# A change to a kernel

A Trainium2 kernel in raw Bass. Each change is traced through the code before it is run; then its result is given, and at the end why.

## The inputs

The reference program's inputs, by name, type and shape:

~~~text
x: float32 [3125, 64]
src: int32 [100000]
dst: int32 [100000]
edge_attr_64: float32 [100000, 64]
edge_type_8: int32 [100000]
edge_weight: float32 [100000]
L0_gnn_W0: float32 [64, 64]
L0_gnn_b0: float32 [64]
L0_gnn_a0: float32 [1, 128]
L0_gnn_ab0: float32 [1]
L0_gnn_W1: float32 [64, 64]
L0_gnn_b1: float32 [64]
L0_gnn_a1: float32 [1, 128]
L0_gnn_ab1: float32 [1]
L0_gnn_W2: float32 [64, 64]
L0_gnn_b2: float32 [64]
L0_gnn_a2: float32 [1, 128]
L0_gnn_ab2: float32 [1]
L1_gnn_u: float32 [16, 64]
L1_gnn_W1a: float32 [128, 128]
L1_gnn_b1a: float32 [128]
L1_gnn_W1b: float32 [128, 64]
L1_gnn_b1b: float32 [64]
L1_gnn_W2a: float32 [192, 128]
L1_gnn_b2a: float32 [128]
L1_gnn_W2b: float32 [128, 64]
L1_gnn_b2b: float32 [64]
L2_gnn_weight: float32 [8, 64, 64]
L2_gnn_self_loop_w: float32 [64, 64]
L3_gnn_W1p: float32 [128, 64]
L3_gnn_b1p: float32 [128]
L3_gnn_W1n: float32 [128, 64]
L3_gnn_b1n: float32 [128]
L3_gnn_W2p: float32 [64, 128]
L3_gnn_b2p: float32 [64]
L3_gnn_W2n: float32 [64, 128]
L3_gnn_b2n: float32 [64]
~~~

## The kernel

This version passes the check below. Parts that the changes do not touch are left out, as marked.

~~~python
import concourse.bass as bass
from concourse import mybir
from contextlib import ExitStack, contextmanager
FP32 = mybir.dt.float32
FP16 = mybir.dt.float16
BF16 = mybir.dt.bfloat16
UINT8 = mybir.dt.uint8
INT32 = mybir.dt.int32
INT16 = mybir.dt.int16
ALU = mybir.AluOpType
ACT = mybir.ActivationFunctionType
AX = mybir.AxisListType
P = 128
N = 3125
# ... lines 15 to 29 left out
SLOTS = 3
# ... lines 31 to 37 left out
FIELD = H + 3
# ... lines 39 to 97 left out
    def sem(name):
        held.append(nc.alloc_semaphore(f"{tag}_{name}"))
        return held[-1]
# ... lines 101 to 105 left out
        self.eng, self.sem, self.n = eng, sem, 0
# ... lines 107 to 336 left out
        total, before = sb("total", [P, 1]), sb("before", [P, 2])
# ... lines 338 to 531 left out
        sem = ctx.enter_context(semaphores(nc, "bc"))
# ... lines 533 to 765 left out
def attention_layer(k, layer, att):
# ... lines 767 to 769 left out
    with ExitStack() as ctx, semaphores(nc, tag) as sem:
# ... lines 771 to 787 left out
        sums = k.psum_cols(0, D + 1, N)
# ... lines 789 to 796 left out
        with nc.Block() as block:
# ... lines 798 to 830 left out
            def _(dve):
# ... lines 832 to 895 left out
                if last_layer:
                    v.tensor_copy(sums_t[:, 0:TAKE], sums[:, 0:TAKE]).then_inc(sums_taken, 1)
                else:
                    v.tensor_scalar(sums_t[:, 0:TAKE], sums[:, 0:TAKE], floor[:, :], 0.0, ALU.add, ALU.max)\
                        .then_inc(sums_taken, 1)
                for b in range(0, NT, PER_BANK):
                    dve.wait_ge(turned, b // PER_BANK + 1)
                    n = min(PER_BANK, NT - b)
                    v.tensor_copy(k.acc[0:TN, b:b + n, 0:RESULT],
                                  k.psum[0:TN, b // PER_BANK, 0:n * RESULT].rearrange("p (t c) -> p t c", c=RESULT))
            @block.scalar
            def _(act):
                def exponentials(s, c):
                    act.wait_ge(topped, s * NQ + c + 1)
                    cols = chunk[c]
                    nc.scalar.activation(tops[:, cols], tops[:, cols], ACT.Exp, bias=s_low[:, s:s + 1])\
                        .then_inc(raised, 1)
                nc.scalar.preload_act_table(ACT.Exp)
                for s in range(NT):
                    for c in range(NQ):
                        exponentials(s, c)
                act.wait_ge(used, NT * NQ + NQ)
                if last_layer:
                    nc.scalar.activation(sums_t[:, TAKE:], sums[:, TAKE:], ACT.Copy).then_inc(sums_taken_act, 1)
                else:
                    act.wait_ge(w_ready, 1)
                    nc.scalar.activation(sums_t[:, TAKE:], sums[:, TAKE:], ACT.Relu, bias=floor[:, 0:1])\
                        .then_inc(sums_taken_act, 1)
            @block.gpsimd
            def _(pool):
                for _ in range(MOVED_SEARCH + len(MOVED_DENSE[layer])):
                    staged.scatter(pool)
                if last_layer:
                    staged.finish(pool)
            @block.tensor
            def _(pe):
                pe.wait_ge(shift_step, 1)
                nc.tensor.transpose(k.psum[0:2 * NGROUP, 7, 0:P], shifts[:, :], k.ident[:, :]).then_inc(shift_step, 1)
                def add_up(s, c):
                    pe.wait_ge(masked, s * NQ + c + 1 + NQ)
                    for a in range(CUTS[c], CUTS[c + 1], BANK):
                        b = min(a + BANK, N)
                        last = nc.tensor.matmul(sums[:, a:b], k.z[:, s, 0:D + 1], probs[:, a:b], start=s == 0, stop=True,
                                                skip_group_check=True)
                    last.then_inc(used, 1)
                if layer:
                    pe.wait_ge(z_ready, 1)
                for s in range(NT):
                    for c in range(NQ):
                        add_up(s, c)
                pe.wait_ge(sums_taken, 1)
                if not last_layer:
                    pe.wait_ge(w_ready, 1)
                for t in range(NT):
                    at = (t % PER_BANK) * RESULT
                    to, tile = k.psum[0:TN, t // PER_BANK, at:at + RESULT], sums_t[:, t * TN:(t + 1) * TN]
                    if t == TAKE // TN:
                        pe.wait_ge(sums_taken_act, 1)
                    if last_layer:
                        last = nc.tensor.transpose(to, tile, k.ident[0:D + 1, 0:D + 1])
                    else:
                        last = nc.tensor.matmul(to, tile, w_next[:, :], start=True, stop=True)
                    if t % PER_BANK == PER_BANK - 1 or t == NT - 1:
                        last.then_inc(turned, 1)
def over_columns(a, count):
    return a.unsqueeze(2).broadcast_to([a.shape[0], a.shape[1], count])
def over_tiles(a, tiles):
    return a.unsqueeze(1).broadcast_to([a.shape[0], tiles, a.shape[1]])
def piece_row(c, every):
    i = c % NT
    return i if every else i // NB * LOOKED_UP + i % NB // 2
def edge_pass(k, tag, kind, pieces, table, width, cols):
    nc = k.nc
    LOADS, READ_AHEAD = 5, 3
    SPELL_AHEAD, LOOK_AHEAD = 6, 3
    ROW_SLOTS, DST_SLOTS, MSG_SLOTS, SUM_SLOTS = 8, 4, 4, 3
    edges, relations = kind == "edges", kind == "relations"
    HOT_SLOTS = 3 if relations else 8
    KEY_ROWS, KEY_AHEAD, HOT_AHEAD = 4, 6, 5
    SPELL_AHEAD = 8 if relations else SPELL_AHEAD
    KEY_BANKS = 2 if edges or relations else 0
    LOOKUPS = [c for c in range(NCHUNK) if by_lookup(c) or not relations]
    FETCHES = [c for c in range(NCHUNK) if c not in LOOKUPS]
    LOOKUP_NO = {c: n for n, c in enumerate(LOOKUPS)}
# ... lines 980 to 985 stand in the diff
        described, spelled, hot_made, looked_up = sem("described"), sem("spelled"), sem("hot_made"), sem("looked_up")
        key_taken, rows_taken, msg_made, dst_made = sem("key_taken"), sem("rows_taken"), sem("msg_made"), sem("dst_made")
        added, evacuated, step = sem("added"), sem("evacuated"), sem("step")
        rec_in = [sem(f"rec_in{y}") for y in range(LOADS)]
        rows_in = [sem(f"rows_in{y}") for y in range(ROW_SLOTS)]
# ... lines 991 to 996 stand in the diff
        if edges:
            rec = sb("rec", [P, LOADS, FILL * SLOTS, REC])
            sums = sb("sums", [P, SUM_SLOTS, SLOTS, FIELD])
            square = sb("square", [P, 2, SLOTS * P])
        if relations:
            rows = sb("rows", [P, ROW_SLOTS, SLOTS, width])
            key_rows = sb("key_rows", [P, KEY_ROWS, SLOTS * P], FP16)
            hot_src = sb("hot_src", [P, HOT_SLOTS, RELS, SLOTS * P], BF16)
            hot_dst16 = sb("hot_dst16", [P, DST_SLOTS, SLOTS, BIN_ROWS], BF16)
            msg = sb("msg", [P, MSG_SLOTS, SLOTS, 3 * D], BF16)
        else:
            hot_src = sb("hot_src", [P, HOT_SLOTS, SLOTS * P], BF16)
            msg = sb("msg", [P, MSG_SLOTS, SLOTS, cols])
        if kind == "near":
            factor = sb("factor", [P, MSG_SLOTS, SLOTS, 2])
        left_rec, left_f = sb("left_rec", [P, REC]), sb("left_f", [P, 1])
        left_no = sb("left_no", [P, 1], INT32)
        left_row, left_out = sb("left_row", [P, width]), sb("left_out", [P, FIELD])
        left_dst = k.big
        wide = 2 * D if relations else cols
        totals = sb("totals", [BIN_ROWS, 2, SLOTS, wide])
        placed = [sem("placed0"), sem("placed1")]
        bins_of = lambda j: range(j * SLOTS, (j + 1) * SLOTS)
        def parts_placed(y, triples):
            return 16 * sum(len(bin_parts(b)) for j in range(y, triples, 2) for b in bins_of(j))
        def key_bank(n):
            return k.psum[:, n % KEY_BANKS, 0:SLOTS * P]
        def row_bank(n):
            if relations:
                return k.psum[:, 2 + 2 * (n % 2):4 + 2 * (n % 2), :]
            return k.psum[:, KEY_BANKS + n % ROW_BANKS, 0:SLOTS * found].rearrange("p (s c) -> p s c", c=found)
        def sum_bank(j):
            return k.psum[0:BIN_ROWS, 6 + j % 2, 0:SLOTS * wide].rearrange("p (w c) -> p w c", c=wide)
        with nc.Block() as block:
            @block.sync
            def _(sp):
                def place(j):
                    sp.wait_ge(evacuated, j + 1)
                    for b in bins_of(j):
                        for m, rows_now, tile, at in bin_parts(b):
                            sp.dma_start(k.acc[at:at + rows_now, tile, 0:wide],
                                         totals[m:m + rows_now, j % 2, b % SLOTS, :]).then_inc(placed[j % 2], 16)
                def store_hot(b):
                    for c in range(b * FILL, (b + 1) * FILL):
                        if looks_up(c):
                            n = LOOKUP_NO[c]
                            sp.wait_ge(hot_made, n + 1)
                            sp.dma_start(k.hot_rows[n, :, :], hot_src[:, n % HOT_SLOTS, :]).then_inc(hot_io[n % HOT_SLOTS], 16)
                placed_to = 0
                if edges:
                    for b in range(NCHUNK // FILL):
                        if b >= LOADS:
                            sp.wait_ge(rows_taken, (b - LOADS + 1) * FILL)
                        done = b * FILL - (LOADS + 1) * FILL
                        if done >= NT and done % NT == 0:
                            place(done // NT - 1)
                            placed_to = done // NT
                        first = b * FILL * SLOTS * P
                        source = k.slots[first:first + FILL * SLOTS * P, :]
                        sp.dma_start(rec[:, b % LOADS, :, :].rearrange("p (c s) f -> p c (s f)", s=SLOTS),
                                     source.rearrange("(c p s) f -> p c (s f)", p=P, s=SLOTS)).then_inc(rec_in[b % LOADS], 16)
                        if b >= LOADS - 1:
                            store_hot(b - LOADS + 1)
                    for b in range(NCHUNK // FILL - LOADS + 1, NCHUNK // FILL):
                        store_hot(b)
                    for y in range(HOT_SLOTS):
                        sp.wait_ge(hot_io[y], 16 * len(range(y, len(LOOKUPS), HOT_SLOTS)))
                elif not relations:
                    for n in range(len(LOOKUPS)):
                        if n >= HOT_SLOTS:
                            sp.wait_ge(looked_up, n - HOT_SLOTS + 1)
                        done = n - HOT_SLOTS - LOOK_AHEAD - 3
                        if done >= NT and done % NT == 0:
                            place(done // NT - 1)
                            placed_to = done // NT
                        sp.dma_start(hot_src[:, n % HOT_SLOTS, :], k.hot_rows[n, :, :]).then_inc(hot_io[n % HOT_SLOTS], 16)
                for j in range(placed_to, NTRIPLE):
                    place(j)
                left_count = sp.value_load(k.left_tiles[0:1, 0:1], min_val=1, max_val=EPAD // P)
                with sp.Fori(0, left_count) as i:
                    sp.wait_ge(left_free, i + 1)
                    sp.sem_inc(fence, 1)
                    sp.dma_start(left_rec[:, :], k.slots[bass.ds(i * P + LEFT, P), :]).then_inc(left_in, 16)
            @block.gpsimd
            def _(pool):
                for n, c in enumerate(FETCHES):
                    if n >= ROW_SLOTS:
                        pool.wait_ge(added, FETCHES[n - ROW_SLOTS] + 1)
                    for s in range(SLOTS):
                        at = c * SLOTS + s
                        pool.indirect_dma_start(rows[:, n % ROW_SLOTS, s, 0:width], None, table,
                                                bass.IndirectOffsetOnAxis(k.slot_rel[:, at:at + 1], 0))\
                            .then_inc(rows_in[n % ROW_SLOTS], 16)
                left_count = pool.value_load(k.left_tiles[0:1, 0:1], min_val=1, max_val=EPAD // P)
                with pool.Fori(0, left_count) as i:
                    pool.wait_ge(left_idx, i + 1)
                    pool.sem_inc(fence, 1)
                    pool.indirect_dma_start(left_row[:, :], None, table,
                                            bass.IndirectOffsetOnAxis(left_no[:, 0:1], 0)).then_inc(left_rows, 16)
            @block.vector
            def _(dve):
                v, chain = nc.vector, Chain(dve, step)
                def describe(b):
                    got = rec[:, b % LOADS, :, :]
                    at = slice(b * FILL * SLOTS, (b + 1) * FILL * SLOTS)
                    i, triple = b * FILL % NT, b * FILL // NT
                    from_bin = k.bin_first[:, triple * SLOTS:(triple + 1) * SLOTS].unsqueeze(1).broadcast_to([P, FILL, SLOTS])
                    by_chunk = lambda a: a.rearrange("p (t s) -> p t s", s=SLOTS)
                    dve.wait_ge(rec_in[b % LOADS], 16 * (b // LOADS + 1))
                    first = k.tile_first[:, i:i + FILL, :].rearrange("p t s -> p (t s)")
                    v.tensor_tensor(by_chunk(k.slot_dst[:, at]), by_chunk(got[:, :, H + 4]), from_bin, ALU.subtract)
                    v.tensor_copy(k.slot_w[:, at, :], got[:, :, H + 1:H + 3])
                    v.scalar_tensor_tensor(k.slot_rel[:, at], got[:, :, H + 3], float(RELS), got[:, :, H + 5],
                                           ALU.mult, ALU.add)
                    chain.link(v.tensor_tensor(k.slot_lo[:, at], got[:, :, H + 3], first, ALU.subtract))
                    v.scalar_tensor_tensor(k.slot_key[:, at], got[:, :, H + 5], float(P), k.slot_lo[:, at],
                                           ALU.mult, ALU.add).then_inc(described, 1)
                def hot_source(c):
                    n = LOOKUP_NO[c]
                    dve.wait_ge(key_taken, n + 1)
                    if n >= HOT_SLOTS:
                        dve.wait_ge(looked_up, n - HOT_SLOTS + 1)
                    for rel in range(RELS):
                        last = v.tensor_scalar(hot_src[:, n % HOT_SLOTS, rel, :], key_rows[:, n % KEY_ROWS, :],
                                               k.lane[:, rel:rel + 1], None, ALU.is_equal)
                    last.then_inc(hot_made, 1)
                def hot_target(c):
                    if c >= DST_SLOTS:
                        dve.wait_ge(added, c - DST_SLOTS + 1)
                    to = hot_dst16 if relations and looks_up(c) else hot_dst
                    shape = [P, SLOTS, BIN_ROWS]
                    v.tensor_tensor(to[:, c % DST_SLOTS, :, :], k.bin_lane[:, :].unsqueeze(1).broadcast_to(shape),
                                    slots(k.slot_dst, c).unsqueeze(2).broadcast_to(shape), ALU.is_equal)\
                        .then_inc(dst_made, 1)
                def weigh(c):
                    got = looked(c)
                    if c >= MSG_SLOTS:
                        dve.wait_ge(rows_taken, c - MSG_SLOTS + 1)
                    v.tensor_tensor(factor[:, c % MSG_SLOTS, :, :], got[:, :, D:D + 2], slots(k.slot_w, c), ALU.mult)\
                        .then_inc(weighed, 1)
                def looked(c):
                    dve.wait_ge(looked_up, LOOKUP_NO[c] + 1)
                    return row_bank(LOOKUP_NO[c])
                def message(c):
# ... lines 1141 to 1147 stand in the diff
                        return
                    if c >= MSG_SLOTS:
                        dve.wait_ge(added, c - MSG_SLOTS + 1)
                    to = msg[:, c % MSG_SLOTS, :, :].rearrange("p s (a f) -> p s a f", a=2)
                    if kind == "near":
                        by = factor[:, c % MSG_SLOTS, :, :]
                        dve.wait_ge(weighed, c + 1)
                        x = got[:, :, 0:D].unsqueeze(2).broadcast_to([P, SLOTS, 2, D])
                    else:
# ... lines 1157 to 1162 stand in the diff
                if relations:
                    for c in range(HOT_AHEAD):
                        if looks_up(c):
                            hot_source(c)
                if kind == "near":
                    weigh(0)
                for c in range(NCHUNK):
                    if edges and c % FILL == 0 and c // FILL + READ_AHEAD < NCHUNK // FILL:
                        describe(c // FILL + READ_AHEAD)
                    if relations and c + HOT_AHEAD < NCHUNK and looks_up(c + HOT_AHEAD):
                        hot_source(c + HOT_AHEAD)
                    hot_target(c)
                    if kind == "near" and c + 1 < NCHUNK:
# ... lines 1176 to 1181 stand in the diff
                    dve.wait_ge(placed[y], parts_placed(y, NTRIPLE))
                if relations:
                    chain.link(v.tensor_tensor(k.acc[:, :, 0:D], k.acc[:, :, 0:D], k.acc[:, :, D:2 * D], ALU.add))
                left_count = dve.value_load(k.left_tiles[0:1, 0:1], min_val=1, max_val=EPAD // P)
                with dve.Fori(0, left_count) as i:
                    dve.wait_ge(left_in, i * 16 + 16)
                    dve.sem_inc(fence, 1)
                    if relations:
                        v.scalar_tensor_tensor(left_no[:, :], left_rec[:, H + 3:H + 4], float(RELS),
                                               left_rec[:, H + 5:H + 6], ALU.mult, ALU.add).then_inc(left_idx, 1)
                    else:
                        v.tensor_copy(left_no[:, :], left_rec[:, H + 3:H + 4]).then_inc(left_idx, 1)
                    v.tensor_scalar(left_dst[:, :, :], k.all_rows[:, :, :], left_rec[:, H + 4:H + 5], None, ALU.is_equal)\
                        .then_inc(left_hot, 1)
                    dve.wait_ge(left_rows, i * 16 + 16)
                    dve.sem_inc(fence, 1)
                    if edges:
                        v.tensor_copy(left_out[:, H:FIELD], left_rec[:, H:FIELD])
                        v.tensor_tensor(left_out[:, 0:H], left_row[:, :], left_rec[:, 0:H], ALU.add).then_inc(left_step, 1)
                        dve.wait_ge(left_step, i * 2 + 1)
                        v.tensor_scalar(left_out[:, 0:H], left_out[:, 0:H], 0.0, None, ALU.max).then_inc(left_step, 1)
                        dve.wait_ge(left_step, i * 2 + 2)
                    elif relations:
                        v.tensor_copy(left_out[:, 0:D], left_row[:, :]).then_inc(left_step, 1)
                        dve.wait_ge(left_step, i + 1)
                    elif kind == "near":
                        v.tensor_tensor(left_out[:, H:H + 2], left_row[:, D:D + 2], left_rec[:, H + 1:H + 3], ALU.mult)\
                            .then_inc(left_step, 1)
                        dve.wait_ge(left_step, i * 2 + 1)
                        v.tensor_scalar(left_out[:, 0:D], left_row[:, 0:D], left_out[:, H:H + 1], None, ALU.mult)
                        v.tensor_scalar(left_out[:, D:2 * D], left_row[:, 0:D], left_out[:, H + 1:H + 2], None, ALU.mult)\
                            .then_inc(left_step, 1)
                        dve.wait_ge(left_step, i * 2 + 2)
                    else:
                        v.tensor_scalar(left_out[:, 0:D], left_row[:, 0:D], left_rec[:, H + 1:H + 2], None, ALU.mult)
                        v.tensor_scalar(left_out[:, D:2 * D], left_row[:, D:2 * D], left_rec[:, H + 2:H + 3], None, ALU.mult)\
                            .then_inc(left_step, 1)
                        dve.wait_ge(left_step, i + 1)
                    dve.sem_inc(left_msg, 1)
                    dve.wait_ge(left_sum, i + 1)
                    dve.sem_inc(fence, 1)
                    to, main = k.acc, D if relations else H
                    for b in range(0, NT, 4):
                        n = min(4, NT - b)
                        bank = k.psum[:, b // 4, :].rearrange("p (t c) -> p t c", c=P)
                        last = v.tensor_tensor(to[:, b:b + n, 0:main], to[:, b:b + n, 0:main], bank[:, 0:n, 0:main], ALU.add)
                    if edges:
                        last = v.tensor_tensor(k.acc[:, :, H:FIELD], k.acc[:, :, H:FIELD],
                                               k.psum[:, 7, 0:NT * 3].rearrange("p (t c) -> p t c", c=3), ALU.add)
                    last.then_inc(left_free, 1)
                dve.wait_ge(left_free, 2)
            @block.scalar
            def _(act):
                def take_key(c):
                    n = LOOKUP_NO[c]
                    act.wait_ge(spelled, n + 1)
                    if n >= KEY_ROWS:
                        act.wait_ge(hot_made, n - KEY_ROWS + 1)
                    nc.scalar.activation(key_rows[:, n % KEY_ROWS, :], key_bank(n), ACT.Copy).then_inc(key_taken, 1)
                def take_rows(c):
                    n = LOOKUP_NO[c]
                    act.wait_ge(looked_up, n + 1)
                    if n >= MSG_SLOTS:
                        act.wait_ge(added, LOOKUPS[n - MSG_SLOTS] + 1)
                    got = row_bank(n)
                    nc.scalar.activation(msg[:, n % MSG_SLOTS, 0:2, :], got[:, 0, 0:6 * D].rearrange("p (s c) -> p s c", s=2),
                                         ACT.Copy)
                    nc.scalar.activation(msg[:, n % MSG_SLOTS, 2, :], got[:, 1, 0:3 * D], ACT.Copy).then_inc(msg_made, 1)
                def rectify(c):
                    act.wait_ge(rows_taken, c + 1)
                    if c >= MSG_SLOTS:
                        act.wait_ge(added, c - MSG_SLOTS + 1)
                    nc.scalar.activation(msg[:, c % MSG_SLOTS, :, :], sums[:, c % SUM_SLOTS, :, :], ACT.Relu)\
                        .then_inc(msg_made, 1)
                def square_key(c):
                    n = LOOKUP_NO[c]
                    act.wait_ge(spelled, n + 1)
                    if n >= 2:
                        act.wait_ge(hot_made, n - 1)
                    nc.scalar.activation(square[:, n % 2, :], key_bank(n), ACT.Square, bias=k.minus_lane[:, 0:1])\
                        .then_inc(squared, 1)
                def hot_source(c):
                    n = LOOKUP_NO[c]
                    act.wait_ge(squared, n + 1)
                    if n >= HOT_SLOTS:
                        act.wait_ge(looked_up, n - HOT_SLOTS + 1)
                        act.wait_ge(hot_io[n % HOT_SLOTS], 16 * (n // HOT_SLOTS))
                    nc.scalar.activation(hot_src[:, n % HOT_SLOTS, :], square[:, n % 2, :], ACT.Relu, bias=k.ones[:, 0:1],
                                         scale=-1.0).then_inc(hot_made, 1)
                def evacuate(j):
                    act.wait_ge(added, (j + 1) * NT)
                    if j >= 2:
                        act.wait_ge(placed[j % 2], parts_placed(j % 2, j))
                    nc.scalar.activation(totals[:, j % 2, :, :], sum_bank(j), ACT.Copy).then_inc(evacuated, 1)
# ... lines 1276 to 1282 stand in the diff
                    if edges and 0 <= ahead - 1 < NCHUNK and looks_up(ahead - 1):
                        hot_source(ahead - 1)
                    if relations and 0 <= c + KEY_AHEAD < NCHUNK and looks_up(c + KEY_AHEAD):
                        take_key(c + KEY_AHEAD)
                    if relations and 0 <= c + 1 < NCHUNK and looks_up(c + 1):
                        take_rows(c + 1)
                    if c % NT == 1 and c > NT:
                        evacuate(c // NT - 1)
                evacuate(NTRIPLE - 1)
            @block.tensor
            def _(pe):
                def spell(c):
                    n = LOOKUP_NO[c]
                    if edges:
                        pe.wait_ge(described, c // FILL + 1)
                    if n >= KEY_BANKS:
                        pe.wait_ge(key_taken if relations else squared, n - KEY_BANKS + 1)
                    key = k.slot_key if relations else k.slot_lo
                    for s in range(SLOTS):
                        at = c * SLOTS + s
                        last = nc.tensor.matmul(key_bank(n)[:, s * P:(s + 1) * P], key[:, at:at + 1].broadcast_to([P, P]),
                                                k.ident16[:, :], start=s == 0, stop=True, skip_group_check=True)
                    last.then_inc(spelled, 1)
                def look_up(c):
                    n, row = LOOKUP_NO[c], piece_row(c, not relations)
                    if edges or relations:
                        pe.wait_ge(hot_made, n + 1)
                    else:
                        pe.wait_ge(hot_io[n % HOT_SLOTS], 16 * (n // HOT_SLOTS + 1))
                    got = row_bank(n)
                    if relations:
                        if n >= 2:
                            pe.wait_ge(msg_made, n - 1)
                        for s in range(SLOTS):
                            to = got[:, s // 2, s % 2 * 3 * D:(s % 2 + 1) * 3 * D]
                            for r in range(RELS):
                                last = nc.tensor.matmul(to, hot_src[:, n % HOT_SLOTS, r, s * P:(s + 1) * P], pieces[:, row, r, :],
                                                        start=s != 1 and r == 0, stop=True, skip_group_check=True)
                    else:
                        if n >= ROW_BANKS:
                            pe.wait_ge(rows_taken, LOOKUPS[n - ROW_BANKS] + 1)
                        for s in range(SLOTS):
                            for piece in range(3):
                                last = nc.tensor.matmul(got[:, s, :], hot_src[:, n % HOT_SLOTS, s * P:(s + 1) * P],
                                                        pieces[:, row, piece, :], start=s == 0 and piece == 0, stop=True,
                                                        skip_group_check=True)
                    last.then_inc(looked_up, 1)
                def add_up(c):
# ... lines 1331 to 1338 stand in the diff
                        pe.wait_ge(rows_in[n % ROW_SLOTS], 16 * SLOTS * (n // ROW_SLOTS + 1))
                    if i == 0 and j >= 2:
                        pe.wait_ge(evacuated, j - 1)
                    for s in range(SLOTS):
                        to, first, y = sum_bank(j)[:, s, :], i == 0 and s == 0, c % DST_SLOTS
                        if relations and looks_up(c):
                            got = msg[:, LOOKUP_NO[c] % MSG_SLOTS, s, :]
                            nc.tensor.matmul(to, hot_dst16[:, y, s, :], got[:, 0:2 * D], start=first, stop=True,
                                             skip_group_check=True)
                            last = nc.tensor.matmul(to[:, 0:D], hot_dst16[:, y, s, :], got[:, 2 * D:3 * D], start=False,
                                                    stop=True, skip_group_check=True)
                        else:
                            got = rows[:, n % ROW_SLOTS, s, :] if relations else msg[:, c % MSG_SLOTS, s, :]
                            last = nc.tensor.matmul(to[:, 0:D] if relations else to, hot_dst[:, y, s, :], got, start=first, stop=True,
                                                    skip_group_check=True)
                    last.then_inc(added, 1)
                for c in range(-SPELL_AHEAD, NCHUNK):
                    if KEY_BANKS and c + SPELL_AHEAD < NCHUNK and looks_up(c + SPELL_AHEAD):
                        spell(c + SPELL_AHEAD)
                    if 0 <= c + LOOK_AHEAD < NCHUNK and looks_up(c + LOOK_AHEAD):
                        look_up(c + LOOK_AHEAD)
                    if c >= 0:
                        add_up(c)
                pe.wait_ge(evacuated, NTRIPLE)
                left_count = pe.value_load(k.left_tiles[0:1, 0:1], min_val=1, max_val=EPAD // P)
                with pe.Fori(0, left_count) as i:
                    pe.wait_ge(left_hot, i + 1)
                    pe.wait_ge(left_msg, i + 1)
                    pe.sem_inc(fence, 1)
                    main = D if relations else H
                    got = left_row if relations else left_out
                    for t in range(NT):
                        last = nc.tensor.matmul(k.psum[:, t // 4, t % 4 * P:t % 4 * P + main], left_dst[:, t, :],
                                                left_out[:, 0:main], start=t % 4 == 0, stop=True, skip_group_check=True)
                    if edges:
                        for t in range(NT):
                            last = nc.tensor.matmul(k.psum[:, 7, t * 3:t * 3 + 3], left_dst[:, t, :], left_out[:, H:FIELD],
                                                    start=t == 0, stop=True, skip_group_check=True)
                    last.then_inc(left_sum, 1)
class NodePhase:
    def __init__(self, k, tag):
        self.k, self.tag = k, tag
        self.before = self.load = self.store = self.after = None
        self.w_mid = self.w_out = self.mid_bias = None
        self.kdim = self.cols = 0
        self.roots_before = self.roots_after = 0
        self.tables = []
        self.step_table = self.take = None
        self.least = False
        self.loads = self.moves = None
        self.global_bias = False
    def build(self):
        k, nc, tag = self.k, self.k.nc, self.tag
        with ExitStack() as ctx, semaphores(nc, tag) as sem:
            step, staged, turned, copied = sem("step"), sem("staged"), sem("turned"), sem("copied")
            mid_sum, mid_ready, out_sum, taken = sem("mid_sum"), sem("mid_ready"), sem("out_sum"), sem("taken")
            self.sent = [sem("sent0"), sem("sent1")]
            self.inner = sem("inner")
            self.root_in, self.root_out = sem("root_in"), sem("root_out")
            self.fold_in, self.fold_out = sem("fold_in"), sem("fold_out")
            table_ready, written, stored = sem("table_ready"), sem("written"), sem("stored")
            ps_t = k.psum_cols(0, max(self.kdim, 1), NB * P)
            ps_mid = k.psum_cols(2, H, NB * P)
            width = P if self.cols <= P else 512
            ps_out = k.psum_cols(3 if width > P else 4, P, NB * width).rearrange("p (t c) -> p t c", c=width)
            def out_bank(i):
                return ps_out if width > P else \
                    k.psum_cols(4 + i % 2 * 2, P, NB * P).rearrange("p (t c) -> p t c", c=P)[:, :, 0:self.cols]
            OUT_BANKS = 1 if width > P else 2
            ins, turned_in = [k.node_in], [k.node_inT]
            if self.load:
                ins.append(ctx.enter_context(nc.sbuf_tensor(f"{tag}_in", [P, NB, H], FP32)))
                turned_in.append(ctx.enter_context(nc.sbuf_tensor(f"{tag}_inT", [P, NB * P], FP32)))
            with nc.Block() as block:
                @block.vector
                def _(dve):
                    chain = Chain(dve, step)
                    if self.before:
                        self.before(dve, chain)
                    if self.load:
# ... lines 1419 to 1574 left out
        phase.before = before
# ... lines 1576 to 1610 left out
    phase.after = after
# ... lines 1612 to 1632 left out
    phase.before, phase.after = before, after
# ... lines 1634 to 1659 left out
    phase.before, phase.store = before, store
# ... lines 1661 to 1675 left out
    phase.before, phase.after = before, after
# ... lines 1677 to 1721 left out
    phase.after = after
# ... lines 1723 to 1744 left out
    phase.before, phase.after = before, after
# ... lines 1746 to 1760 left out
    phase.after = after
# ... lines 1762 to 1779 left out
def program(nc, dram, out):
    with ExitStack() as ctx:
# ... lines 1782 to 1797 left out
        with nc.sbuf_tensor("edge_pieces", [P, NT, 3, FIELD], BF16) as pieces:
            edge_table(k, pieces)
            edge_pass(k, "ep", "edges", pieces, k.edge_rows, H, FIELD)
        edge_mean(k)
        node_mlp(k)
        with nc.sbuf_tensor("rel_pieces", [P, looked_up, RELS, 3 * D], BF16) as pieces:
            with nc.sbuf_tensor("rel_rest", [P, LOOKED_UP, RELS * D], FP32) as k.rel_rest:
                relation_table(k, pieces)
            edge_pass(k, "rp", "relations", pieces, k.rel_rows, D, D)
# ... lines 1807 to 1859 left out
~~~

## The check

Each version is built for the chip and then run in the instruction-level simulator with its race detector on. The run must end, and the outputs must be finite and agree with the reference within bounds. A version can fail by a data race, a semaphore race, a deadlock, NaN or inf, wrong values, a read of memory that it has not written, or a refusal by the build. The simulator fills memory that was never written with NaN and refuses most reads of bytes that still belong to an earlier tile.

## Change 1, to the kernel above

~~~diff
--- before.py
+++ after.py
@@ -980,6 +980,9 @@
     FETCH_NO = {c: n for n, c in enumerate(FETCHES)}
     ROW_BANKS = 6 - KEY_BANKS
     looks_up = lambda c: c in LOOKUP_NO
+    vector_cuts = lambda c: c % 3 == 1
+    cut_by_vector = lambda c: (c + 2) // 3
+    cut_by_scalar = lambda c: c - cut_by_vector(c)
     slots = lambda a, c: a[:, c * SLOTS:(c + 1) * SLOTS]
     with ExitStack() as ctx, semaphores(nc, tag) as sem:
         sb = lambda name, shape, dt=FP32: ctx.enter_context(nc.sbuf_tensor(f"{tag}_{name}", shape, dt))
@@ -991,6 +994,7 @@
         left_in, left_idx, left_rows = sem("left_in"), sem("left_idx"), sem("left_rows")
         left_hot, left_msg, left_sum, left_step = sem("left_hot"), sem("left_msg"), sem("left_sum"), sem("left_step")
         left_free, fence, weighed, squared = sem("left_free"), sem("fence"), sem("weighed"), sem("squared")
+        vector_msg = sem("vector_msg")
         hot_io = [sem(f"hot_io{y}") for y in range(HOT_SLOTS)]
         found = FIELD if edges else width
         hot_dst = sb("hot_dst", [P, DST_SLOTS, SLOTS, BIN_ROWS])
@@ -1141,7 +1145,8 @@
                     got = looked(c)
                     if edges:
                         if c >= SUM_SLOTS:
-                            dve.wait_ge(msg_made, c - SUM_SLOTS + 1)
+                            dve.wait_ge(msg_made, cut_by_scalar(c - SUM_SLOTS + 1))
+                            dve.wait_ge(vector_msg, cut_by_vector(c - SUM_SLOTS + 1))
                         part = c % FILL * SLOTS
                         v.tensor_tensor(sums[:, c % SUM_SLOTS, :, :], got, rec[:, c // FILL % LOADS, part:part + SLOTS, 0:FIELD],
                                         ALU.add).then_inc(rows_taken, 1)
@@ -1157,6 +1162,12 @@
                         by, x = slots(k.slot_w, c), got.rearrange("p s (a f) -> p s a f", a=2)
                     v.tensor_tensor(to, x, by.unsqueeze(3).broadcast_to([P, SLOTS, 2, D]), ALU.mult)\
                         .then_inc(rows_taken, 1)
+                def rectify(c):
+                    dve.wait_ge(rows_taken, c + 1)
+                    if c >= MSG_SLOTS:
+                        dve.wait_ge(added, c - MSG_SLOTS + 1)
+                    v.tensor_scalar(msg[:, c % MSG_SLOTS, :, :], sums[:, c % SUM_SLOTS, :, :], 0.0, None, ALU.max)\
+                        .then_inc(vector_msg, 1)
                 if edges:
                     for b in range(READ_AHEAD):
                         describe(b)
@@ -1176,6 +1187,8 @@
                         weigh(c + 1)
                     if not relations:
                         message(c)
+                    if edges and vector_cuts(c):
+                        rectify(c)
                 dve.sem_inc(left_free, 1)
                 dve.wait_ge(evacuated, NTRIPLE)
                 for y in range(2):
@@ -1276,7 +1289,7 @@
                 nc.scalar.preload_act_table(ACT.Copy)
                 for c in range(-SPELL_AHEAD, NCHUNK):
                     ahead = c + SPELL_AHEAD - 1
-                    if edges and c >= 0:
+                    if edges and c >= 0 and not vector_cuts(c):
                         rectify(c)
                     if edges and 0 <= ahead < NCHUNK and looks_up(ahead):
                         square_key(ahead)
@@ -1331,8 +1344,12 @@
                     j, i = c // NT, c % NT
                     pe.wait_ge(dst_made, c + 1)
                     n = FETCH_NO.get(c, 0)
-                    if not relations:
-                        pe.wait_ge(msg_made if edges else rows_taken, c + 1)
+                    if edges and vector_cuts(c):
+                        pe.wait_ge(vector_msg, cut_by_vector(c + 1))
+                    elif edges:
+                        pe.wait_ge(msg_made, cut_by_scalar(c + 1))
+                    elif not relations:
+                        pe.wait_ge(rows_taken, c + 1)
                     elif looks_up(c):
                         pe.wait_ge(msg_made, LOOKUP_NO[c] + 1)
                     else:
~~~

### Trace

1. The diff, hunk by hunk.
- Hunk 1 adds `vector_cuts(c)`, `cut_by_vector(c) = (c + 2) // 3` and `cut_by_scalar(c) = c - cut_by_vector(c)`.
- Hunk 2 adds the semaphore `vector_msg`.
- Hunk 3 replaces the one `msg_made` wait of `message` (edges) by two. It guards `sums`, slot `c % 3`.
- Hunk 4 adds a Vector `rectify(c)`. It reads `sums` slot `c % 3`, writes `msg` slot `c % 4`, and increments `vector_msg`.
- Hunk 5 calls it after `message(c)`.
- Hunk 6 skips those chunks in the Scalar loop.
- Hunk 7 changes the waits at the head of `add_up(c)` on the Tensor queue.

2. Counting by hand. The chunks cut by Vector are 1, 4, 7, and so on. The number of them below c should be 0, 0, 1, 1, 1, 2, 2 for c = 0 to 6. The formula `(c + 2) // 3` gives 0, 1, 1, 1, 2, 2, 2. The two disagree at c = 1 and c = 4, and at every c with c % 3 == 1. There the formula counts one Vector chunk too many, so `cut_by_scalar` counts one Scalar chunk too few: 0 in place of 1 at c = 1, and 2 in place of 3 at c = 4. The question is which waits are called with such an argument.

3. Hunk 3, `message(c)`, called with c - 2.
- At c = 3 the argument is 1. The waits are `msg_made >= 0` and `vector_msg >= 1`. Slot 0 of `sums` was read by Scalar's `rectify(0)`, which is the first `msg_made` increment, and no wait asks for it.
- At c = 4 the argument is 2: `msg_made >= 1` and `vector_msg >= 1`. Chunk 1 was cut by Vector, so this is right.
- At c = 5 the argument is 3: `msg_made >= 2`, which covers chunks 0 and 2. This is right.
- At c = 6 the argument is 4: `msg_made >= 2`, but the reader of slot 0 is Scalar's `rectify(3)`, the third increment. It is one short again, and so on for every c that is a multiple of 3.

4. Could the inflated `vector_msg` demand hang the Vector queue? At c = 6 it asks for 2, and `rectify(4)` was issued on the same queue after `message(4)`, ahead of `message(6)`. At c = 3 it asks for 1, from `rectify(1)`, also ahead. The extra chunk counted is always c - 2, already issued. There is no hang here.

5. Does some other wait order Scalar's `rectify(0)` before `message(3)`? `looked(3)` waits `looked_up >= 4`, from `look_up(3)`, which waits `hot_made >= 4`. In the Scalar loop `hot_source(3)` is called with `ahead - 1 = c + 4 = 3`, so at c = -1, while `rectify(0)` comes at c = 0. `hot_target(3)` has no `added` wait, since 3 < 4. Nothing in that chain includes `rectify(0)`. The write of `sums` slot 0 by Vector and its read by Scalar are unordered. The middle trip c = 6 is alike: `looked_up >= 7` leads back to `hot_source(6)` at Scalar's c = 2, before `rectify(3)`. `hot_target(6)` asks `added >= 3`, meaning `add_up(2)`, which waits `msg_made >= 2`. That leaves `rectify(3)` uncovered too.

6. Hunk 4, operands and the new Vector neighbours. The instruction is a `tensor_scalar` of fp32 `sums` into `msg`, both on 128 partitions in SBUF, with `max` against 0.0. The left-over loop uses the same operation form. `sums` slot c was written by `message(c)` just before on the same queue, and the Trainium skill says a Vector read after write needs a semaphore. `dve.wait_ge(rows_taken, c + 1)` supplies it, so the read is closed. `msg` slot `c % 4` is guarded by `added >= c - 3`. For c = 4 that is `added >= 1`, which `hot_target(4)` already demanded, so no new cycle forms. `vector_msg` is created for every kind but used only under `edges`.

7. Hunk 6: Scalar increments `msg_made` for chunks 0, 2, 3, 5, 6, 8, in that order. The n-th increment belongs to the n-th of these, as step 2's true counts assume.

8. Hunk 7, `add_up(c)`, called with c + 1.
- c = 1: `vector_msg >= cut_by_vector(2) = 1`. Right.
- c = 2: `msg_made >= cut_by_scalar(3) = 2`. Chunks 0 and 2, right.
- c = 4: `vector_msg >= 2`. Right.
- c = 0: `msg_made >= cut_by_scalar(1) = 0`. This is met at once, although `rectify(0)` is the first increment.
- c = 3: `msg_made >= cut_by_scalar(4) = 2`, where 3 is needed.

So every `add_up` of a chunk divisible by 3 may read its `msg` slot before Scalar has written it.

9. Is `add_up(0)` held by anything else? Its other printed wait is `dst_made >= 1`, from `hot_target(0)`, which Vector issues before `message(0)`. Earlier on the Tensor queue at c = 0 stand `spell(6)`, waiting `squared >= 5`, and `look_up(3)`, waiting `hot_made >= 4`. `square_key(4)` and `hot_source(3)` both run at Scalar's c = -1, before `rectify(0)`. `look_up(3)` has n = 3 < ROW_BANKS = 4, so no `rows_taken` wait applies. No path runs from `rectify(0)` to these matmuls. The write of `msg` slot 0 and its read by Tensor are unordered.

10. What a run would show. `rectify(0)` directly follows `hot_source(3)` on Scalar, and Tensor runs the nine matmuls of `look_up(3)` meanwhile, so the write may land in time by luck. If it does not, slot 0 is read unwritten and holds NaN. At chunk 3 the same holds for slot 3, and at later trips for a slot holding an earlier chunk's message. The missing order exists on every schedule, whatever the timing.

11. Knock-on: Vector's `rectify(4)` writes `msg` slot 0 after `added >= 1`. Since `add_up(0)` no longer follows Scalar's `rectify(0)`, that wait does not order the two writers either. At the last trips the pattern repeats for every chunk divisible by 3. The left-over loop and `evacuate` keep their waits.

12. Weighing. The miscounted `cut_by_vector` leaves two kinds of unordered access: `msg` (Scalar write against Tensor read, first at chunk 0) and `sums` (Scalar read against Vector write, first at chunk 3). No deadlock or illegal operand was found. With the race detector on, the first report expected is a data race on `msg` slot 0. A report of unwritten memory or NaN is possible only if Tensor gets there first and is checked before the ordering.

Verdict before the run: it fails with a data race (chance of passing: 3 in 100).

### Result

The version read memory that it had not written, or went out of bounds.

~~~text
RuntimeError: Attempt to read data for sbuf tensor ep_msg (id: 190) accessed memory that's potentially conflicting with
  - a2_probs (line 771, 
~~~

## Trying a fix

Steps 2, 8 and 9 found this: `add_up` waits one `msg_made` increment short at chunks divisible by 3. As step 10 allowed, `ep_msg` is read before any write, where bytes of `a2_probs` lay. The message is cut after "line 771". Correcting `cut_by_vector` mends step 3's `sums` waits too.

~~~diff
--- before.py
+++ after.py
@@ -982,5 +982,5 @@
     looks_up = lambda c: c in LOOKUP_NO
     vector_cuts = lambda c: c % 3 == 1
-    cut_by_vector = lambda c: (c + 2) // 3
+    cut_by_vector = lambda c: (c + 1) // 3
     cut_by_scalar = lambda c: c - cut_by_vector(c)
     slots = lambda a, c: a[:, c * SLOTS:(c + 1) * SLOTS]
~~~

The new formula gives 0, 0, 1, 1, 1, 2, 2 for c = 0 to 6. `add_up(0)` then asks for `msg_made` 1 and `add_up(3)` for 3; `message(3)` asks for 1 and `message(6)` for 3. Every added demand names an earlier chunk's increment, or the same chunk's on the Tensor queue, so no cycle forms. Vector's `rectify` keeps its waits on `rows_taken` and `added`. A hidden second fault is a small remaining risk. Chance of passing: 95 in 100.

The patched version passed the check.

The run confirms that the corrected count passes; the patched version was not run on a chip. The patch cures the fault: Tensor now waits for Scalar's own increment at chunks divisible by 3, with no more order than the buffers need, and Vector keeps its share of the chunks. The same line also corrects the `sums` waits in `message`, which no run tested alone. The printed code shows no other place to mend.

## Why change 1 failed

A wait for at least 0 orders nothing, so at chunk 0 the reader of `msg` was free to come before its first writer. The simulator refuses most reads of bytes that still belong to an earlier tensor, a rule stated with the check. Before the change, Scalar alone made every message in `msg` in the `edges` pass, and `msg_made >= c + 1` protected each read of it.

A chip could go wrong too: by the code nothing holds the matmul back until that write, and the Trainium skill's page "Trainium Architecture — The Big Picture" says engines run in parallel and synchronize only through semaphores. Stale bytes could enter the sums.

The trace in hindsight. Steps 2, 8 and 9 reached the cause and their numbers recount correctly. The weak points are in steps 10, 11 and 12.

Step 10 set Scalar's `rectify(0)` directly after `hot_source(3)`, but left out its own wait, `act.wait_ge(rows_taken, c + 1)`. That wait holds it behind Vector's `message(0)`, which follows `hot_target(0)`, while `add_up(0)` needs only the latter's `dst_made` beside Tensor's earlier matmuls. So the reader could well come first. The printed code shows this, though it does not fix the timing.

Step 10 also said that such a slot "holds NaN". The message shows bytes of an earlier tensor, and the check's own text says most such reads are refused. Step 12 ranked "a data race on `msg` slot 0" first, without support for that report coming before the refusal. The patched version passed once the count was right, which bears out the cause but not that ranking.

Step 11 looked only at `added >= 1` between Scalar's `rectify(0)` and Vector's `rectify(4)`. `message(4)`, ahead of `rectify(4)` on the Vector queue, waits `msg_made >= 1`, as step 3 itself counted, so those two writers are ordered. The same holds for each later chunk divisible by 3 and the chunk four after it.

To carry over. When a change splits one semaphore count between two engines, tabulate the counting helper for its first few arguments against the true count. Where a wait comes out as zero before a buffer's first write, ask whether the reader can reach it first and meet unwritten or earlier bytes, before forecasting a race.
